# Hand-synchronised DLRM tower: embedding gather, split-float32r first layer, Gram-matrix pair features and a three-layer MLP pipelined over five engines

A Trainium2 kernel in raw Bass, reviewed for correctness before it was run.

## The reference

~~~python
import numpy as np
import jax
import jax.numpy as jnp
def _softmax(x, axis=-1):
    return jax.nn.softmax(x, axis=axis)
def _gelu(x):
    return jax.nn.gelu(x, approximate=True)
def _silu(x):
    return jax.nn.silu(x)
def _sigmoid(x):
    return jax.nn.sigmoid(x)
def _layernorm(x, axis=-1, eps=1e-05):
    m = jnp.mean(x, axis=axis, keepdims=True)
    v = jnp.var(x, axis=axis, keepdims=True)
    return (x - m) / jnp.sqrt(v + eps)
def _scatter_add(tgt, idx, src, axis=0):
    return tgt.at[idx].add(src)
def _segment_sum(src, seg, n):
    return jax.ops.segment_sum(src, seg, n)
kernel_name = 'mk_dlrm_tower_d1_rec_r8_9e8956'
def setup_inputs(seed: int=0):
    np.random.seed(seed)
    _w = jnp.asarray
    def _rec_inputs():
        import jax
        import jax.numpy as jnp
        _tk = jax.random.key(seed)
        dense_ctx = jax.random.normal(jax.random.fold_in(_tk, 190), (512, 16), jnp.float32)
        ids = jnp.stack([jax.random.randint(jax.random.fold_in(_tk, 200 + f), (512,), 0, v, jnp.int32) for f, v in enumerate([1000, 1000, 125000, 1250, 1000, 12500, 1250, 1250, 1000, 12500, 1000, 1250, 1250, 1250, 1000, 1000, 1000, 1000, 12500, 12500, 1000, 1250, 1250, 1250, 12500, 12500, 1000])], axis=1)
        tbl_0 = 0.05 * jax.random.normal(jax.random.fold_in(_tk, 500 + 0), (1000, 128), jnp.float32)
        tbl_1 = 0.05 * jax.random.normal(jax.random.fold_in(_tk, 500 + 1), (1000, 128), jnp.float32)
        tbl_2 = 0.05 * jax.random.normal(jax.random.fold_in(_tk, 500 + 2), (125000, 128), jnp.float32)
        tbl_3 = 0.05 * jax.random.normal(jax.random.fold_in(_tk, 500 + 3), (1250, 128), jnp.float32)
        tbl_4 = 0.05 * jax.random.normal(jax.random.fold_in(_tk, 500 + 4), (1000, 128), jnp.float32)
        tbl_5 = 0.05 * jax.random.normal(jax.random.fold_in(_tk, 500 + 5), (12500, 128), jnp.float32)
        tbl_6 = 0.05 * jax.random.normal(jax.random.fold_in(_tk, 500 + 6), (1250, 128), jnp.float32)
        tbl_7 = 0.05 * jax.random.normal(jax.random.fold_in(_tk, 500 + 7), (1250, 128), jnp.float32)
        tbl_8 = 0.05 * jax.random.normal(jax.random.fold_in(_tk, 500 + 8), (1000, 128), jnp.float32)
        tbl_9 = 0.05 * jax.random.normal(jax.random.fold_in(_tk, 500 + 9), (12500, 128), jnp.float32)
        tbl_10 = 0.05 * jax.random.normal(jax.random.fold_in(_tk, 500 + 10), (1000, 128), jnp.float32)
        tbl_11 = 0.05 * jax.random.normal(jax.random.fold_in(_tk, 500 + 11), (1250, 128), jnp.float32)
        tbl_12 = 0.05 * jax.random.normal(jax.random.fold_in(_tk, 500 + 12), (1250, 128), jnp.float32)
        tbl_13 = 0.05 * jax.random.normal(jax.random.fold_in(_tk, 500 + 13), (1250, 128), jnp.float32)
        tbl_14 = 0.05 * jax.random.normal(jax.random.fold_in(_tk, 500 + 14), (1000, 128), jnp.float32)
        tbl_15 = 0.05 * jax.random.normal(jax.random.fold_in(_tk, 500 + 15), (1000, 128), jnp.float32)
        tbl_16 = 0.05 * jax.random.normal(jax.random.fold_in(_tk, 500 + 16), (1000, 128), jnp.float32)
        tbl_17 = 0.05 * jax.random.normal(jax.random.fold_in(_tk, 500 + 17), (1000, 128), jnp.float32)
        tbl_18 = 0.05 * jax.random.normal(jax.random.fold_in(_tk, 500 + 18), (12500, 128), jnp.float32)
        tbl_19 = 0.05 * jax.random.normal(jax.random.fold_in(_tk, 500 + 19), (12500, 128), jnp.float32)
        tbl_20 = 0.05 * jax.random.normal(jax.random.fold_in(_tk, 500 + 20), (1000, 128), jnp.float32)
        tbl_21 = 0.05 * jax.random.normal(jax.random.fold_in(_tk, 500 + 21), (1250, 128), jnp.float32)
        tbl_22 = 0.05 * jax.random.normal(jax.random.fold_in(_tk, 500 + 22), (1250, 128), jnp.float32)
        tbl_23 = 0.05 * jax.random.normal(jax.random.fold_in(_tk, 500 + 23), (1250, 128), jnp.float32)
        tbl_24 = 0.05 * jax.random.normal(jax.random.fold_in(_tk, 500 + 24), (12500, 128), jnp.float32)
        tbl_25 = 0.05 * jax.random.normal(jax.random.fold_in(_tk, 500 + 25), (12500, 128), jnp.float32)
        tbl_26 = 0.05 * jax.random.normal(jax.random.fold_in(_tk, 500 + 26), (1000, 128), jnp.float32)
        _rk = jax.random.fold_in(_tk, 7)
        W_top1 = 0.0161733 * jax.random.normal(jax.random.fold_in(_tk, 801), (3823, 512), jnp.float32)
        W_top2 = 0.0441942 * jax.random.normal(jax.random.fold_in(_tk, 802), (512, 256), jnp.float32)
        W_top3 = 0.0625 * jax.random.normal(jax.random.fold_in(_tk, 803), (256, 1), jnp.float32)
        b_top1 = jnp.zeros((512,), jnp.float32)
        b_top2 = jnp.zeros((256,), jnp.float32)
        return (dense_ctx, ids, tbl_0, tbl_1, tbl_2, tbl_3, tbl_4, tbl_5, tbl_6, tbl_7, tbl_8, tbl_9, tbl_10, tbl_11, tbl_12, tbl_13, tbl_14, tbl_15, tbl_16, tbl_17, tbl_18, tbl_19, tbl_20, tbl_21, tbl_22, tbl_23, tbl_24, tbl_25, tbl_26, W_top1, b_top1, W_top2, b_top2, W_top3)
    dense_ctx, ids, tbl_0, tbl_1, tbl_2, tbl_3, tbl_4, tbl_5, tbl_6, tbl_7, tbl_8, tbl_9, tbl_10, tbl_11, tbl_12, tbl_13, tbl_14, tbl_15, tbl_16, tbl_17, tbl_18, tbl_19, tbl_20, tbl_21, tbl_22, tbl_23, tbl_24, tbl_25, tbl_26, W_top1, b_top1, W_top2, b_top2, W_top3 = _rec_inputs()
    def _L0_rec_setup():
        import jax, jax.numpy as jnp
        import numpy as np
        NUM_FEATURES = 27
        FEATURE_DIM = 128
        BATCH = 2048
        _TRIU_I, _TRIU_J = np.triu_indices(NUM_FEATURES, k=1)
        key = jax.random.key(seed)
        embeddings = jax.random.normal(key, (BATCH, NUM_FEATURES, FEATURE_DIM), dtype=jnp.float32)
        return {'embeddings': embeddings}
    _L0_rec_all = _L0_rec_setup()
    _L0_rec_in = {k: v for k, v in _L0_rec_all.items() if k in ()}
    del _L0_rec_all
    return {'dense_ctx': dense_ctx, 'ids': ids, 'tbl_0': tbl_0, 'tbl_1': tbl_1, 'tbl_2': tbl_2, 'tbl_3': tbl_3, 'tbl_4': tbl_4, 'tbl_5': tbl_5, 'tbl_6': tbl_6, 'tbl_7': tbl_7, 'tbl_8': tbl_8, 'tbl_9': tbl_9, 'tbl_10': tbl_10, 'tbl_11': tbl_11, 'tbl_12': tbl_12, 'tbl_13': tbl_13, 'tbl_14': tbl_14, 'tbl_15': tbl_15, 'tbl_16': tbl_16, 'tbl_17': tbl_17, 'tbl_18': tbl_18, 'tbl_19': tbl_19, 'tbl_20': tbl_20, 'tbl_21': tbl_21, 'tbl_22': tbl_22, 'tbl_23': tbl_23, 'tbl_24': tbl_24, 'tbl_25': tbl_25, 'tbl_26': tbl_26, 'W_top1': W_top1, 'b_top1': b_top1, 'W_top2': W_top2, 'b_top2': b_top2, 'W_top3': W_top3}
def reference(dense_ctx, ids, tbl_0, tbl_1, tbl_2, tbl_3, tbl_4, tbl_5, tbl_6, tbl_7, tbl_8, tbl_9, tbl_10, tbl_11, tbl_12, tbl_13, tbl_14, tbl_15, tbl_16, tbl_17, tbl_18, tbl_19, tbl_20, tbl_21, tbl_22, tbl_23, tbl_24, tbl_25, tbl_26, W_top1, b_top1, W_top2, b_top2, W_top3):
    import jax
    import jax.numpy as jnp
    def _L0_rec_ref(embeddings):
        import jax, jax.numpy as jnp
        import numpy as np
        NUM_FEATURES = 27
        FEATURE_DIM = 128
        BATCH = 2048
        _TRIU_I, _TRIU_J = np.triu_indices(NUM_FEATURES, k=1)
        B = embeddings.shape[0]
        interactions = jnp.einsum('bfd,bgd->bfg', embeddings, embeddings)
        flat_interactions = interactions[:, _TRIU_I, _TRIU_J]
        flat_embeddings = embeddings.reshape(B, -1)
        return jnp.concatenate([flat_embeddings, flat_interactions], axis=1)
    e = jnp.stack([tbl_0[ids[:, 0]], tbl_1[ids[:, 1]], tbl_2[ids[:, 2]], tbl_3[ids[:, 3]], tbl_4[ids[:, 4]], tbl_5[ids[:, 5]], tbl_6[ids[:, 6]], tbl_7[ids[:, 7]], tbl_8[ids[:, 8]], tbl_9[ids[:, 9]], tbl_10[ids[:, 10]], tbl_11[ids[:, 11]], tbl_12[ids[:, 12]], tbl_13[ids[:, 13]], tbl_14[ids[:, 14]], tbl_15[ids[:, 15]], tbl_16[ids[:, 16]], tbl_17[ids[:, 17]], tbl_18[ids[:, 18]], tbl_19[ids[:, 19]], tbl_20[ids[:, 20]], tbl_21[ids[:, 21]], tbl_22[ids[:, 22]], tbl_23[ids[:, 23]], tbl_24[ids[:, 24]], tbl_25[ids[:, 25]], tbl_26[ids[:, 26]]], axis=1)
    z = _L0_rec_ref(e)
    z = z.reshape(z.shape[0], -1)
    h = jnp.concatenate([z, dense_ctx], axis=1)
    h = jnp.maximum(h @ W_top1 + b_top1, 0.0)
    h = jnp.maximum(h @ W_top2 + b_top2, 0.0)
    y = h @ W_top3
    return y
_drawn_inputs = setup_inputs
def setup_inputs(seed=0):
    import zlib
    import numpy as np
    out = dict(_drawn_inputs(seed))
    spreads = {'b_top1': (0.0, 0.1), 'b_top2': (0.0, 0.1)}
    factors = {}
    for name, (base, spread) in spreads.items():
        noise = np.random.default_rng([zlib.crc32(name.encode()), seed]).standard_normal(out[name].shape)
        drawn = base * np.exp(spread * noise) if base else spread * noise
        out[name] = jnp.asarray(drawn.astype(out[name].dtype))
    for name, factor in factors.items():
        out[name] = (out[name] * factor).astype(out[name].dtype)
    return out
~~~

## The kernel

A first version; none has passed the check yet.

The kernel computes the whole tower for 512 samples in four tiles of 128. It gathers 27 embedding rows per sample by indirect DMA, transposes them on TensorE, and splits each value into a float32r high and low part so that three fast matmuls stand in for one fp32 product. Pair interactions come from block Gram products of four samples at a time. ScalarE and VectorE evacuate these into `g_hi`/`g_lo`, whose row order matches zero-padded pair rows of `W_top1`, with context and bias in the last chunk. All ordering is by explicit semaphores, and tile t's embeddings overlap tile t-1's pairs and upper layers.

~~~python
import concourse.bass as bass
from concourse import mybir
from contextlib import ExitStack
def dlrm_tower(nc, dense_ctx, ids, tables, W_top1, b_top1, W_top2, b_top2, W_top3, y_out):
    f32, f32r, i32 = mybir.dt.float32, mybir.dt.float32r, mybir.dt.int32
    ALU = mybir.AluOpType
    ACT = mybir.ActivationFunctionType
    P = 128
    B, F = ids.shape
    D = tables[0].shape[1]
    CTX = dense_ctx.shape[1]
    H1, H2 = W_top2.shape
    NT = B // P
    QF = 4
    NQ = -(-F // QF)
    RING = 15
    SPG = 4
    ROWS = P // SPG
    NG = P // SPG
    HG = NG // 2
    GSTEP = 128
    NF = F - 1
    CI = -(-NF // 4)
    CW = F + CI
    STAGE = 3
    CTX_AT = (NF - 4 * (CI - 1)) * ROWS
    K_LAST = CTX_AT + ROWS
    PAIR0 = F * D
    CTX0 = PAIR0 + F * (F - 1) // 2
    HC = H1 // P
    MC = H2 // P
    assert B == NT * P and D == P and CTX < ROWS and H1 == 512 and F <= ROWS
    def pair_row(f):
        return PAIR0 + f * (F - 1) - f * (f - 1) // 2
    def quad_features(q):
        return range(QF * q, min(QF * q + QF, F))
    ctx = ExitStack()
    with ctx:
        def sb(name, shape, dt):
            return ctx.enter_context(nc.sbuf_tensor(name, shape, dt))
        def sem(name):
            return ctx.enter_context(nc.semaphore(name))
        w_hi = sb("w_hi", [P, CW, H1], f32r)
        w_lo = sb("w_lo", [P, CW, H1], f32r)
        e_hi = sb("e_hi", [P, 2, P, ROWS], f32r)
        e_lo = sb("e_lo", [P, 2, P, ROWS], f32r)
        g_hi = sb("g_hi", [P, CI, P], f32r)
        g_lo = sb("g_lo", [P, CI, P], f32r)
        rows = sb("rows", [P, RING, D], f32)
        stage = sb("stage", [P, STAGE, H1], f32)
        h1 = stage[:, 0, :]
        h1T = stage[:, 0, :].rearrange("p (c b) -> p c b", c=HC)
        h2T = stage[:, 0, 0:MC * P].rearrange("p (m b) -> p m b", m=MC)
        y_row = stage[0:1, 0, MC * P:MC * P + P]
        w2 = stage[:, 1:3, :].rearrange("p a (c n) -> p (a c) n", n=H2)
        ids_sb = sb("ids_sb", [P, NT, F], i32)
        ctx_sb = sb("ctx_sb", [P, NT, CTX], f32)
        b2 = sb("b2", [P, MC], f32)
        w3 = sb("w3", [P, MC], f32)
        ident = sb("ident", [P, P], f32)
        h1_ps = [ctx.enter_context(nc.psum_tensor(f"h1_ps{i}", [P, H1], f32)) for i in range(2)]
        tp_ps = [ctx.enter_context(nc.psum_tensor(f"tp_ps{i}", [P, QF, P], f32)) for i in range(2)]
        gram_ps = ctx.enter_context(nc.psum_tensor("gram_ps", [P, 4 * 512], f32))
        h1T_ps = gram_ps[:, 0:HC * P]
        h2_ps = gram_ps[:, 512:512 + MC * P].rearrange("p (m b) -> p m b", m=MC)
        y_ps = gram_ps[0:1, 1024:1024 + P]
        ids0_loaded = sem("ids0_loaded")
        ids_loaded = sem("ids_loaded")
        ctx_loaded = sem("ctx_loaded")
        ident_zeroed = sem("ident_zeroed")
        ident_ready = sem("ident_ready")
        pads_ready = sem("pads_ready")
        rows_landed = [sem(f"rows_landed{i}") for i in range(RING)]
        w_landed = [sem(f"w_landed{i}") for i in range(STAGE)]
        stage_zeroed = sem("stage_zeroed")
        w_hi_ready = sem("w_hi_ready")
        w_lo_ready = sem("w_lo_ready")
        small_loaded = sem("small_loaded")
        transposed = sem("transposed")
        e_hi_ready = sem("e_hi_ready")
        e_lo_ready = sem("e_lo_ready")
        gram_done = sem("gram_done")
        g_hi_ready = sem("g_hi_ready")
        g_lo_ready = sem("g_lo_ready")
        h1_done = sem("h1_done")
        h1_ready = sem("h1_ready")
        h1_transposed = sem("h1_transposed")
        h1T_ready = sem("h1T_ready")
        h2_done = sem("h2_done")
        h2_ready = sem("h2_ready")
        y_done = sem("y_done")
        y_ready = sem("y_ready")
        y_stored = sem("y_stored")
        def samples(e, t, f0, f1):
            return e[:, t % 2, :, f0:f1].rearrange("p b f -> p f b")
        def w_dmas(c):
            return 1 if c < F else 4
        def w_count(c):
            return 16 * sum(w_dmas(i) for i in range(c % STAGE, c + 1, STAGE))
        def w_chunks_with(k):
            if k < NQ:
                return list(quad_features(k))
            after = k - NQ
            return [c for c in range(F, CW) if min((c - F) // 3, 2) == after]
        def evac_parts():
            for q in range(4):
                for j in range(SPG):
                    yield j, q, len(range(q, NF, 4))
        def gram_view(half, j, q, n):
            v = gram_ps[ROWS * j:ROWS * j + F, :].rearrange("p (g x) -> p x g", x=GSTEP)
            return v[:, j * NF + q:j * NF + q + 4 * (n - 1) + 1:4, :]
        def pair_view(g, half, j, q, n):
            v = g[ROWS * q:ROWS * q + F, 0:n, :].rearrange("p c (g s) -> p c g s", s=SPG)
            return v[:, :, half * HG:(half + 1) * HG, j]
        block = ctx.enter_context(nc.Block())
        @block.sync
        def _(sp):
            ids_v = ids.rearrange("(t p) f -> p t f", p=P)
            sp.dma_start(ids_sb[:, 0, :], ids_v[:, 0, :]).then_inc(ids0_loaded, 16)
            for c in range(F):
                if c >= STAGE:
                    sp.wait_ge(w_lo_ready, c - STAGE + 1)
                sp.dma_start(stage[:, c % STAGE, :], W_top1[c * D:(c + 1) * D, :]).then_inc(w_landed[c % STAGE], 16)
                if c == 1:
                    sp.dma_start(ids_sb[:, 1:NT, :], ids_v[:, 1:NT, :]).then_inc(ids_loaded, 16)
                    sp.dma_start(ctx_sb[:, :, :], dense_ctx.rearrange("(t p) f -> p t f", p=P)).then_inc(ctx_loaded, 16)
            for c in range(F, CW):
                slot = stage[:, c % STAGE, :]
                sp.wait_ge(stage_zeroed, c - F + 1)
                for q in range(4):
                    f = 4 * (c - F) + q
                    if f < NF:
                        n = F - 1 - f
                        sp.dma_start(slot[ROWS * q + f + 1:ROWS * q + F, :],
                                     W_top1[pair_row(f):pair_row(f) + n, :]).then_inc(w_landed[c % STAGE], 16)
                if c == CW - 1:
                    sp.dma_start(slot[CTX_AT:CTX_AT + CTX, :],
                                 W_top1[CTX0:CTX0 + CTX, :]).then_inc(w_landed[c % STAGE], 16)
                    sp.dma_start(slot[CTX_AT + CTX:CTX_AT + CTX + 1, :],
                                 b_top1.rearrange("(a n) -> a n", a=1)).then_inc(w_landed[c % STAGE], 16)
            sp.wait_ge(w_lo_ready, CW)
            sp.dma_start(w2, W_top2.rearrange("(c p) n -> p c n", p=P)).then_inc(small_loaded, 16)
            with nc.allow_non_contiguous_dma(reason="256 values"):
                sp.dma_start(b2[:, :], b_top2.rearrange("(m p) -> p m", p=P)).then_inc(small_loaded, 16)
                sp.dma_start(w3[:, :], W_top3.rearrange("(m p) o -> p (m o)", p=P)).then_inc(small_loaded, 16)
            for t in range(NT):
                sp.wait_ge(y_ready, t + 1)
                sp.dma_start(y_out[t * P:(t + 1) * P, :].rearrange("p o -> o p"), y_row).then_inc(y_stored, 16)
            sp.wait_ge(y_stored, 16 * NT)
        @block.gpsimd
        def _(pool):
            nc.gpsimd.memset(ident[:, :], 0.0).then_inc(ident_zeroed, 1)
            pool.wait_ge(ident_zeroed, 1)
            nc.gpsimd.affine_select(out=ident[:, :], in_=ident[:, :], compare_op=ALU.not_equal, fill=1.0,
                                    base=0, pattern=[[-1, P]], channel_multiplier=1).then_inc(ident_ready, 1)
            for k in range(NT * NQ):
                t, q = divmod(k, NQ)
                if k == 0:
                    pool.wait_ge(ids0_loaded, 16)
                if k == NQ:
                    pool.wait_ge(ids_loaded, 16)
                for f in quad_features(q):
                    n = t * F + f
                    if n >= RING:
                        old_t, old_f = divmod(n - RING, F)
                        pool.wait_ge(transposed, old_t * NQ + old_f // QF + 1)
                    nc.gpsimd.indirect_dma_start(
                        rows[:, n % RING, :], None, tables[f],
                        bass.IndirectOffsetOnAxis(ids_sb[:, t, f:f + 1], 0)).then_inc(rows_landed[n % RING], 16)
        @block.scalar
        def _(act):
            def split_w(c):
                act.wait_ge(w_landed[c % STAGE], w_count(c))
                nc.scalar.activation(w_hi[:, c, :], stage[:, c % STAGE, :], ACT.Copy).then_inc(w_hi_ready, 1)
            def split_e(t, q):
                k = t * NQ + q
                for c in w_chunks_with(k):
                    split_w(c)
                if q == 0 and t >= 2:
                    act.wait_ge(gram_done, 2 * (t - 1))
                act.wait_ge(transposed, k + 1)
                fs = quad_features(q)
                last = nc.scalar.activation(samples(e_hi, t, fs[0], fs[-1] + 1), tp_ps[k % 2][:, 0:len(fs), :], ACT.Copy)
                if q == NQ - 1:
                    if t >= 1:
                        act.wait_ge(h1_done, t)
                    else:
                        act.wait_ge(pads_ready, 1)
                    last = nc.scalar.activation(g_hi[CTX_AT:CTX_AT + CTX, CI - 1, :],
                                                tp_ps[k % 2][0:CTX, QF - 1, :], ACT.Copy)
                last.then_inc(e_hi_ready, 1)
            def split_gram(t, half):
                act.wait_ge(gram_done, 2 * t + half + 1)
                if half == 0 and t >= 1:
                    act.wait_ge(h1_done, t)
                if half == 0 and t == 0:
                    act.wait_ge(pads_ready, 1)
                for j, q, n in evac_parts():
                    last = nc.scalar.activation(pair_view(g_hi, half, j, q, n), gram_view(half, j, q, n), ACT.Copy)
                    if j == SPG - 1:
                        last.then_inc(g_hi_ready, 1)
            def relu_h1(t):
                act.wait_ge(h1_done, t + 1)
                if t == 0:
                    act.wait_ge(w_lo_ready, CW)
                else:
                    act.wait_ge(y_stored, 16 * t)
                nc.scalar.activation(h1, h1_ps[t % 2][:, :], ACT.Relu).then_inc(h1_ready, 1)
            def relu_h2(t):
                act.wait_ge(h2_done, t + 1)
                if t == 0:
                    act.wait_ge(small_loaded, 48)
                for m in range(MC):
                    last = nc.scalar.activation(h2T[:, m, :], h2_ps[:, m, :], ACT.Relu, bias=b2[:, m:m + 1])
                last.then_inc(h2_ready, 1)
            split_e(0, 0)
            for t in range(NT + 1):
                if t < NT:
                    split_e(t, 1)
                if t >= 1:
                    split_gram(t - 1, 0)
                if t < NT:
                    split_e(t, 2)
                    split_e(t, 3)
                if t >= 1:
                    split_gram(t - 1, 1)
                if t < NT:
                    split_e(t, 4)
                if t >= 1:
                    relu_h1(t - 1)
                if t < NT:
                    split_e(t, 5)
                    split_e(t, 6)
                if t >= 1:
                    relu_h2(t - 1)
                if t + 1 < NT:
                    split_e(t + 1, 0)
        @block.vector
        def _(dve):
            def split_w(c):
                dve.wait_ge(w_hi_ready, c + 1)
                nc.vector.tensor_tensor(w_lo[:, c, :], stage[:, c % STAGE, :], w_hi[:, c, :],
                                        ALU.subtract).then_inc(w_lo_ready, 1)
                if F <= c + STAGE < CW:
                    dve.wait_ge(w_lo_ready, c + 1)
                    nc.vector.memset(stage[:, c % STAGE, :], 0.0).then_inc(stage_zeroed, 1)
            def split_e(t, q):
                k = t * NQ + q
                for c in w_chunks_with(k):
                    split_w(c)
                dve.wait_ge(e_hi_ready, k + 1)
                fs = quad_features(q)
                last = nc.vector.tensor_tensor(samples(e_lo, t, fs[0], fs[-1] + 1), tp_ps[k % 2][:, 0:len(fs), :],
                                               samples(e_hi, t, fs[0], fs[-1] + 1), ALU.subtract)
                if q == NQ - 1:
                    last = nc.vector.tensor_tensor(g_lo[CTX_AT:CTX_AT + CTX, CI - 1, :],
                                                   tp_ps[k % 2][0:CTX, QF - 1, :],
                                                   g_hi[CTX_AT:CTX_AT + CTX, CI - 1, :], ALU.subtract)
                last.then_inc(e_lo_ready, 1)
            def split_gram(t, half):
                for n_q, (j, q, n) in enumerate(evac_parts()):
                    if j == 0:
                        dve.wait_ge(g_hi_ready, 4 * (2 * t + half) + q + 1)
                    last = nc.vector.tensor_tensor(pair_view(g_lo, half, j, q, n), gram_view(half, j, q, n),
                                                   pair_view(g_hi, half, j, q, n), ALU.subtract)
                last.then_inc(g_lo_ready, 1)
            def copy_h1T(t):
                dve.wait_ge(h1_transposed, t + 1)
                nc.vector.tensor_copy(h1T, h1T_ps.rearrange("p (c b) -> p c b", c=HC)).then_inc(h1T_ready, 1)
            def copy_y(t):
                dve.wait_ge(y_done, t + 1)
                nc.vector.tensor_copy(y_row, y_ps).then_inc(y_ready, 1)
            nc.vector.memset(e_hi[:, :, :, F:ROWS].bitcast(f32), 0.0)
            nc.vector.memset(e_lo[:, :, :, F:ROWS].bitcast(f32), 0.0)
            nc.vector.memset(g_hi[:, :, :].bitcast(f32), 0.0).then_inc(pads_ready, 1)
            nc.vector.memset(g_lo[:, :, :].bitcast(f32), 0.0)
            dve.wait_ge(pads_ready, 1)
            nc.vector.memset(g_hi[CTX_AT:K_LAST, CI - 1, :].bitcast(f32), 1.0).then_inc(pads_ready, 1)
            split_e(0, 0)
            for t in range(NT + 1):
                if t < NT:
                    split_e(t, 1)
                if t >= 1:
                    split_gram(t - 1, 0)
                if t < NT:
                    split_e(t, 2)
                    split_e(t, 3)
                if t >= 1:
                    split_gram(t - 1, 1)
                if t < NT:
                    split_e(t, 4)
                    split_e(t, 5)
                if t >= 1:
                    copy_h1T(t - 1)
                if t < NT:
                    split_e(t, 6)
                if t + 1 < NT:
                    split_e(t + 1, 0)
                if t >= 1:
                    copy_y(t - 1)
        @block.tensor
        def _(pe):
            def transposes(t, q):
                k = t * NQ + q
                if k == 0:
                    pe.wait_ge(ident_ready, 1)
                if k >= 2:
                    pe.wait_ge(e_lo_ready, k - 1)
                for i, f in enumerate(quad_features(q)):
                    n = t * F + f
                    pe.wait_ge(rows_landed[n % RING], 16 * (n // RING + 1))
                    last = nc.tensor.transpose(tp_ps[k % 2][:, i, :], rows[:, n % RING, :], ident[:, :])
                if q == NQ - 1:
                    if t == 0:
                        pe.wait_ge(ctx_loaded, 16)
                    last = nc.tensor.transpose(tp_ps[k % 2][0:CTX, QF - 1, :], ctx_sb[:, t, :], ident[:, :])
                last.then_inc(transposed, 1)
            def product(out, hi, lo, whi, wlo, start, stop):
                nc.tensor.matmul(out, hi, whi, start=start, stop=False)
                nc.tensor.matmul(out, hi, wlo, start=False, stop=False)
                return nc.tensor.matmul(out, lo, whi, start=False, stop=stop)
            def embeddings_h1(t, q):
                if q == 0 and t >= 2:
                    pe.wait_ge(h1_ready, t - 1)
                pe.wait_ge(e_lo_ready, t * NQ + q + 1)
                for f in quad_features(q):
                    if t == 0:
                        pe.wait_ge(w_lo_ready, f + 1)
                    product(h1_ps[t % 2][:, :], e_hi[:, t % 2, :, f], e_lo[:, t % 2, :, f],
                            w_hi[:, f, :], w_lo[:, f, :], f == 0, False)
            def gram(t, half):
                if t == 0 and half == 0:
                    pe.wait_ge(pads_ready, 2)
                if half == 1:
                    pe.wait_ge(g_lo_ready, 2 * t + 1)
                for g in range(HG):
                    if half == 0 and g == HG // 2 and t >= 1:
                        pe.wait_ge(y_ready, t)
                    b = SPG * (half * HG + g)
                    out = gram_ps[:, g * GSTEP:g * GSTEP + NF * SPG]
                    hi, lo = e_hi[:, t % 2, b:b + SPG, :], e_lo[:, t % 2, b:b + SPG, :]
                    last = product(out, hi.rearrange("p s f -> p (s f)"), lo.rearrange("p s f -> p (s f)"),
                                   hi[:, :, 0:NF], lo[:, :, 0:NF], True, True)
                last.then_inc(gram_done, 1)
            def pairs_h1(t):
                pe.wait_ge(g_lo_ready, 2 * t + 2)
                for c in range(CI):
                    if t == 0:
                        pe.wait_ge(w_lo_ready, F + c + 1)
                    k = P if c < CI - 1 else K_LAST
                    last = product(h1_ps[t % 2][:, :], g_hi[0:k, c, :], g_lo[0:k, c, :],
                                   w_hi[0:k, F + c, :], w_lo[0:k, F + c, :], False, c == CI - 1)
                last.then_inc(h1_done, 1)
            def transpose_h1(t):
                pe.wait_ge(h1_ready, t + 1)
                for c in range(HC):
                    last = nc.tensor.transpose(h1T_ps[:, c * P:(c + 1) * P], h1[:, c * P:(c + 1) * P], ident[:, :])
                last.then_inc(h1_transposed, 1)
            def layer2(t):
                pe.wait_ge(h1T_ready, t + 1)
                if t == 0:
                    pe.wait_ge(small_loaded, 48)
                for m in range(MC):
                    for c in range(HC):
                        last = nc.tensor.matmul(h2_ps[:, m, :], w2[:, c, m * P:(m + 1) * P], h1T[:, c, :],
                                                start=c == 0, stop=c == HC - 1)
                last.then_inc(h2_done, 1)
            def layer3(t):
                pe.wait_ge(h2_ready, t + 1)
                for m in range(MC):
                    last = nc.tensor.matmul(y_ps, w3[:, m:m + 1], h2T[:, m, :], start=m == 0, stop=m == MC - 1)
                last.then_inc(y_done, 1)
            transposes(0, 0)
            for t in range(NT + 1):
                if t < NT:
                    transposes(t, 1)
                    embeddings_h1(t, 0)
                    transposes(t, 2)
                    embeddings_h1(t, 1)
                if t >= 1:
                    gram(t - 1, 1)
                if t < NT:
                    transposes(t, 3)
                    embeddings_h1(t, 2)
                    transposes(t, 4)
                    embeddings_h1(t, 3)
                if t >= 1:
                    pairs_h1(t - 1)
                if t < NT:
                    transposes(t, 5)
                    embeddings_h1(t, 4)
                if t >= 1:
                    transpose_h1(t - 1)
                if t < NT:
                    transposes(t, 6)
                    embeddings_h1(t, 5)
                if t >= 1:
                    layer2(t - 1)
                if t + 1 < NT:
                    transposes(t + 1, 0)
                if t < NT:
                    embeddings_h1(t, 6)
                if t >= 1:
                    layer3(t - 1)
                if t < NT:
                    gram(t, 0)
_TABLES = [f"tbl_{f}" for f in range(27)]
_INS = ["dense_ctx", "ids"] + _TABLES + ["W_top1", "b_top1", "W_top2", "b_top2", "W_top3"]
def kernel(**inputs):
    import numpy as _np
    import concourse.bacc as _bacc
    from concourse import mybir as _mybir
    from concourse.bass_utils import run_bass_kernel_spmd as _run
    nc = _bacc.Bacc("TRN2", target_bir_lowering=False, num_devices=1, dynamic_dma_scratch_size=2048)
    arrays, aps = {}, {}
    for name in _INS:
        a = _np.ascontiguousarray(inputs[name])
        arrays[f"in_{name}"] = a
        aps[name] = nc.dram_tensor(f"in_{name}", a.shape, _mybir.dt.from_np(a.dtype), kind="ExternalInput").ap()
    y = nc.dram_tensor("out_y", (aps["ids"].shape[0], 1), _mybir.dt.from_np(_np.dtype("float32")),
                       kind="ExternalOutput").ap()
    dlrm_tower(nc, aps["dense_ctx"], aps["ids"], [aps[n] for n in _TABLES], aps["W_top1"], aps["b_top1"],
               aps["W_top2"], aps["b_top2"], aps["W_top3"], y)
    return _run(nc, [arrays], core_ids=[0]).results[0]["out_y"]
~~~

## The check

The check is the build for the chip, then a run in the instruction-level simulator with its race detector on. The run must end, and the outputs must be finite and agree with the reference within bounds. The ways it can end:

A. it passes
B. a data race: two accesses to the same memory (SBUF, PSUM or DRAM) that nothing orders, a PSUM bank conflict among them
C. a semaphore race: a wait that different increments can meet, or an increment or clear that is not ordered with a wait and can change what the wait sees
D. deadlock or hang: instructions wait on each other for ever, whether the build finds the cycle, the simulator stops, or the run times out
E. NaN or inf turns up in an output or on the way
F. wrong values: finite, but they differ from the reference by more than the check allows
G. a read of memory that was never written or still holds another tile's data, or an access out of bounds
H. the build refuses the kernel: no space, an operand or instruction that the hardware rules do not allow, or a check of the builder such as low-precision accumulation
I. the chip stops the program with an error

## The review, before the run

**Gram evacuation (least trust).** `gram_ps` fills four PSUM banks: 16 groups of 128 columns. Each `gram_view(half, j, q, n)` takes partitions 32j to 32j+26 and strides over all 16 groups, so every part touches all four banks in quadrant j.

ScalarE issues q=0 for j=0..3, posts `g_hi_ready`, and goes straight on to q=1, j=0. VectorE waits `4 * (2 * t + half) + q + 1`, so it starts q=0, j=0 at that moment. VectorE part q is ordered after ScalarE parts up to q, but nothing orders it against ScalarE parts q+1 to 3.

Both engines then read the same banks in the same quadrant for comparable times, since each part has 96 or 112 elements per partition. The data is safe because both only read. The Trainium skill's PSUM page, however, says two engines on one bank and quadrant collide, reads against reads included. A detector that applies this rule reports a PSUM bank conflict at tile 0, half 0. One that needs a write in the pair stays silent.

**Other PSUM.** Usage is 2+2+4 = 8 banks.
- `tp_ps[k % 2]`: the rewrite waits `e_lo_ready, k - 1`. VectorE follows ScalarE through `e_hi_ready`. Safe.
- `h1_ps`: alternates, and the rewrite waits `h1_ready, t - 1`. Safe.
- `h1T_ps`, `h2_ps`, `y_ps`: banks 0, 1, 2 of `gram_ps`. They are entered after `g_lo_ready, 2 * t + 2` and left through `h1T_ready`, `h2_ready` and, at g=8, `y_ready`. Safe.
- Accumulation groups sharing a bank never interleave, so `start` clears nothing live.

**g_hi context rows.** ScalarE waits only `pads_ready, 1` before writing partitions 64–79 of chunk 6, while VectorE's 1.0 memset raises it to 2. The order still holds: memset, then `split_e(0,4)`, `e_lo_ready` 5, `transposes(0,6)`, `transposed` 7. This relies on in-order completion within VectorE. Later tiles wait `h1_done, t`.

**Stage ring.** Chunks 24–30 zero slots for 27–33, seven `stage_zeroed` counts for seven waits. Every pair chunk has four DMAs; the last is two pair runs, context and bias. `w_count(27)` = 16·(9+4) = 208, which matches. `w2` and `h1` reuse the slots after `w_lo_ready` 34. `h1`, `h1T`, `h2T` and `y_row` share slot 0 in a closed chain ending in `y_stored, 16 * t`.

**Rows ring.** There are 15 semaphores with one DMA in flight each. Reuse waits for the quad holding n−15. Safe.

**Deadlock.** The TensorE, ScalarE and VectorE orders were traced through tiles 0 and 1 and the drain. For example, `split_e(1,5)` precedes `copy_h1T(0)` on VectorE, and its transpose precedes `transpose_h1(0)`. No cycle was found.

**e buffers.** Reuse waits `gram_done, 2 * (t - 1)`. Safe.

**Indices and uninitialised reads.** `pair_row` matches the triu order; 3456+351 = 3807 = `CTX0`. Gram column j·26+4c+q lands in `g[32q+f', c, 4g+j]`. Unwanted f' rows meet zero weights. Rows 27–31 of `e` and `g` are memset, and chunk 6 uses K=96, all written.

**Space and build.** SBUF totals 227,008 bytes per partition. With 2,048 bytes of scratch, 227,328 remain, so only 320 are left for padding and constants. Other build risks are float32 memsets feeding float32r matmuls through `bitcast(f32)`, and a flat 104-column output against a 4×26 moving operand. Mixed start partitions on VectorE pair one PSUM input with one SBUF input, outside the SBUF-input rule.

**Numerics.** hi·hi + hi·lo + lo·hi drops only lo·lo. Layers two and three are fp32. Fine.

Chances: A 27%, B 44%, C 3%, D 2%, E 1%, F 4%, G 2%, H 16%, I 1%.
Forecast: B.

## The result

The version failed with a data race.

~~~text
PsumBankConflict: PSUM bank conflict (core 0): DVE READ(gram_ps) and the earlier Activation READ(gram_ps) both use PSUM bank 4, partitions 0-31, and nothing orders them: the earlier instruction is Activation instruction #56 and engine DVE is only synchronized with Activation instructions through #47. Two engines may not access one 2048-byte PSUM bank within the same 32-partition quadrant at the same time, reads included and whether or not their bytes overlap (here partitions 0-26 on Activation and 0-26 on DVE): the bank is one single-ported RAM per partition and the hardware does not arbitrate. On trn2 the NEFF runs to completion and NRT reports TRAINIUM_NC_ERROR_TYPE_PSUM_COLLISION (NRT_EXEC_COMPLETED_WITH_ERR, code 1004), a colliding read can return corrupted data and a colliding Activation or DVE write is mostly dropped; measured for every pairing of a PE write, an Activation read or write and a DVE read or write in one block, clean across quadrants and across banks. Order the two with a semaphore wait, or put them on different banks. (neuron-cc's scheduler fences such pairs, in a pass concourse does not run; Tile serializes the accesses to each PSUM bank.)
Prior Instruction I-682 : ACT Activation out=[dt.float32r@g_hi_set+86016:[[896, 27], [128, 6], [4, 16]]] in=[dt.float32@gram_ps_set+3:[[2048, 27], [4, 6], [128, 16]], 0, 1, 0] func=ActivationFunctionType.Copy 
Current Instruction I-989 : DVE TensorTensor wait:S[g_hi_ready]>=1 out=[dt.float32r@g_lo_set:[[896, 27], [128, 7], [4, 16]]] in=[dt.float32@gram_ps_set:[[2048, 27], [4, 7], [128, 16]], dt.float32r@g_hi_set:[[896, 27], [128, 7], [4, 16]]] op=AluOpType.subtract 
~~~

## The repair

A later version passed the same check. Against the failing version:

~~~diff
--- before.py
+++ after.py
@@ -103,8 +103,8 @@
             after = k - NQ
             return [c for c in range(F, CW) if min((c - F) // 3, 2) == after]
         def evac_parts():
-            for q in range(4):
-                for j in range(SPG):
+            for j in range(SPG):
+                for q in range(4):
                     yield j, q, len(range(q, NF, 4))
         def gram_view(half, j, q, n):
             v = gram_ps[ROWS * j:ROWS * j + F, :].rearrange("p (g x) -> p x g", x=GSTEP)
@@ -197,7 +197,7 @@
                     act.wait_ge(pads_ready, 1)
                 for j, q, n in evac_parts():
                     last = nc.scalar.activation(pair_view(g_hi, half, j, q, n), gram_view(half, j, q, n), ACT.Copy)
-                    if j == SPG - 1:
+                    if q == 3:
                         last.then_inc(g_hi_ready, 1)
             def relu_h1(t):
                 act.wait_ge(h1_done, t + 1)
@@ -258,9 +258,9 @@
                                                    g_hi[CTX_AT:CTX_AT + CTX, CI - 1, :], ALU.subtract)
                 last.then_inc(e_lo_ready, 1)
             def split_gram(t, half):
-                for n_q, (j, q, n) in enumerate(evac_parts()):
-                    if j == 0:
-                        dve.wait_ge(g_hi_ready, 4 * (2 * t + half) + q + 1)
+                for j, q, n in evac_parts():
+                    if q == 0:
+                        dve.wait_ge(g_hi_ready, SPG * (2 * t + half) + j + 1)
                     last = nc.vector.tensor_tensor(pair_view(g_lo, half, j, q, n), gram_view(half, j, q, n),
                                                    pair_view(g_hi, half, j, q, n), ALU.subtract)
                 last.then_inc(g_lo_ready, 1)
~~~

## Which parts matter

Each of these was run through the same check:

- only the part of the repair at lines 106 to 107 (from `for q in range(4):`) of the failing version: passed the check
- only the part of the repair at lines 200 to 200 (from `if j == SPG - 1:`) of the failing version: failed with a data race, as before
- only the part of the repair at lines 261 to 263 (from `for n_q, (j, q, n) in enumerate(evac_parts()):`) of the failing version: failed with a data race, as before

## Why

**The fault.** ScalarE and VectorE walk the same sixteen Gram parts in the same order, with `for q in range(4):` outside and `for j in range(SPG):` inside. The quadrant a part reads depends on j alone, because `gram_view` takes `gram_ps[ROWS * j:ROWS * j + F, :]`. Its stride of 128 columns over sixteen groups makes each part cross all four banks of `gram_ps`. Every sweep of q therefore visits all four quadrants again.

ScalarE posts `g_hi_ready` when `j == SPG - 1`, that is, after each sweep of q. VectorE waits when `j == 0` for `4 * (2 * t + half) + q + 1`. After the first post, VectorE may read quadrant 0 with q=0 while ScalarE is still to read quadrant 0 with q=1, 2 and 3. The value in `g_hi` is ready, but the bank is still in use.

**The message, counted out.** ScalarE issues 43 activations before `split_gram(0, 0)`:
- 35 for the seven quads of tile 0: five each, from the weight chunks, the quad itself and, in the last quad, the context copy.
- 4 in `split_e(1, 0)` and 4 in `split_e(1, 1)`, each with three pair chunks and one quad.

The sixteen parts are then #44 to #59. The first post sits on the fourth part, #47 (q=0, j=3), which is the number VectorE is synchronised through. #56 is the thirteenth part (q=3, j=0). The dump agrees: `gram_ps_set+3` is column `j * NF + q` = 3, and `g_hi_set+86016` is partition 86016/896 = 96 = 32·3. The VectorE instruction has offset 0 and waits `S[g_hi_ready]>=1`, so it is q=0, j=0 of tile 0, half 0. `h1_ps` and `tp_ps` fill four banks, which is consistent with the first bank of `gram_ps` being bank 4.

By the same count #48 and #52 (q=1 and q=2, j=0) are unordered against that read too. Why the message names #56 and not those is not settled.

**The repair.** The deciding lines are 106 to 107, which put j outside and q inside. Alone they passed. ScalarE then finishes quadrants 0, 1 and 2 and starts posting on its thirteenth part (j=3, q=0). VectorE's first four parts are all in quadrant 0 and wait for counts 1 to 4, while ScalarE has only quadrant 3 left. After count 4 ScalarE is done with this half. This is real ordering, not a silenced check.

The other two parts failed alone with a data race; their messages are not shown, so the following is derived from the code.
- Line 200 alone posts on the last four parts, q=3 with j=0 to 3. VectorE passes count 1 and runs q=0 through j=1 to 3 without a further wait, while ScalarE may still read those quadrants with q=3.
- Lines 261 to 263 alone leave the post after each sweep, so the first VectorE part again meets ScalarE's later quadrant 0 parts.

With the new loop order these two changes are not needed to pass. They move the post to the end of each quadrant and make VectorE wait per quadrant, so it can start after ScalarE's fourth part instead of its thirteenth. How much time this saves is not shown. Writing `SPG` for `4` in the wait and dropping `enumerate` change no number.

The next half cannot bring ScalarE back early: `gram(t, 1)` waits `g_lo_ready, 2 * t + 1`, and ScalarE's second half waits for `gram_done`.

## On a chip

Yes, wherever the two engines are on the same bank of one quadrant at the same time. The Trainium skill's PSUM page measured a ScalarE read against a VectorE read on one bank and quadrant: the run ends with status 1004 and colliding reads mostly return wrong data, which here would corrupt `g_hi` or `g_lo`. This kernel was not run on a chip.

## The review in hindsight

The forecast was right, and for the right reason. The deciding step was "VectorE part q is ordered after ScalarE parts up to q, but nothing orders it against ScalarE parts q+1 to 3", joined to the observation that every part crosses all four banks in quadrant j. It placed the conflict at tile 0, half 0, where the tool reported it.

It also did not stop at "The data is safe because both only read", but went on to the rule that reads collide with reads. The remaining doubt, "One that needs a write in the pair stays silent", concerned the detector and not the kernel. The message settles it: "reads included and whether or not their bytes overlap".

The second largest worry, the build (16%), did not come about: this version reached the simulator, and the repaired one, whose shown changes leave every buffer alone, passed. The 320 bytes of spare SBUF were therefore enough.

## What to carry to other kernels

When two engines evacuate the same PSUM tensor, order them by bank and 32-partition quadrant, not only by the data one hands to the other; two reads collide as well. A semaphore that says a value is ready does not say that its producer has left the bank. List for each consumer step which banks and quadrants the producer still has to visit. Making the quadrant the outer loop on both engines can help; check for each quadrant, not only the first, that the consumer waits for a count posted on or after the producer's last access there, and that the producer does not come back before the consumer is done.
